# A change to a kernel

A Trainium2 kernel in raw Bass. Each change is traced through the code before it is run; then its result is given, and at the end why.

## The inputs

The reference program's inputs, by name, type and shape:

~~~text
x: float32 [4, 1024, 256]
ctx_1024: float32 [4, 64, 256]
L0_attn_W_qkv: float32 [256, 768]
L0_attn_b_qkv: float32 [768]
L0_attn_W_out: float32 [256, 256]
L0_attn_b_out: float32 [256]
L0_xattn_Wq: float32 [256, 256]
L0_xattn_bq: float32 [256]
L0_xattn_Wk: float32 [256, 256]
L0_xattn_bk: float32 [256]
L0_xattn_Wv: float32 [256, 256]
L0_xattn_bv: float32 [256]
L0_xattn_Wo: float32 [256, 256]
L0_xattn_bo: float32 [256]
L0_ffn_W_fc: float32 [1024, 256]
L0_ffn_ln_w: float32 [1024]
L0_ffn_ln_b: float32 [1024]
L0_ffn_W_proj: float32 [256, 1024]
~~~

## The kernel

This version passes the check below. Parts that the changes do not touch are left out, as marked.

~~~python
from contextlib import ExitStack
import concourse.bass as bass
from concourse import mybir
F32 = mybir.dt.float32
BF16 = mybir.dt.bfloat16
F32R = mybir.dt.float32r
ALU = mybir.AluOpType
ACT = mybir.ActivationFunctionType
AX = mybir.AxisListType
P = 128
B, S, E = 4, 1024, 256
H, D = 16, 16
CTX = 64
F = 1024
T = B * S
CH = 512
NCH = T // CH
BLK = CH // P
KT = E // P
HG = 4
NG = H // HG
# ... lines 22 to 28 stand in the diff
SLOTS_Q = (0, 0, 1)
SLOTS_K = (0, 1, 0)
STRIPS = 2
# ... lines 32 to 38 stand in the diff
ABS_EPS = 1e-6
RING_PHASE = (("s", 2, 0), ("q2", 1, 0), ("s", 3, 0), ("s", 4, 0), ("s", 5, 0), ("s", 6, 0), ("out", 0, 1), ("out", 1, 1),
# ... lines 41 to 43 left out
PHASES = range(-2, NCH + 2)
# ... lines 45 to 62 stand in the diff
    x_v = x.rearrange("(c b p) e -> c p b e", b=BLK, p=P)
    out_v = out.rearrange("(c b p) e -> c p b e", b=BLK, p=P)
    ctx = ExitStack()
    with ctx:
        def sb(name, shape, dt=F32, where=ctx):
            return where.enter_context(nc.sbuf_tensor(name, shape, dt))
        def sem(name):
            return ctx.enter_context(nc.semaphore(name))
        ps = ctx.enter_context(nc.psum_tensor("ps", [P, 8, 512], F32))
        ident = sb("ident", [P, P])
        head_mask = sb("head_mask", [P, 8])
        half_mask = sb("half_mask", [P, 2])
# ... lines 75 to 78 left out
        b_out = sb("b_out", [P, E])
        b_q2 = sb("b_q2", [P, 2])
        b_k2 = sb("b_k2", [P, 2])
        b_v2 = sb("b_v2", [P, E])
        b_o2 = sb("b_o2", [P, E])
        ln_w = sb("ln_w", [P, HT])
        ln_b = sb("ln_b", [P, HT])
# ... lines 86 to 125 stand in the diff
        mt = sb("mt", [PARTS * 16, P], F32, ab)
        ab.close()
        on_raw = sb("on_raw", [P, KT, CH])
        r_raw = sb("r_raw", [P, KT, CH])
        onT = sb("onT", [P, KT, CH])
        x_in = sb("x_in", [P, BLK, E])
# ... lines 132 to 134 left out
        x2 = sb("x2", [P, BLK, E])
        x2_f = sb("x2_f", [P, 2, BLK, E])
        xn_1 = sb("xn_1", [P, BLK, E])
        xn_2 = sb("xn_2", [P, BLK, E])
        xn2T = sb("xn2T", [P, KT, CH])
        xn3T = sb("xn3T", [P, 2, KT, CH])
        q2T = sb("q2T", [P, KT, CH])
        nmx = sb("nmx", [P, 2 * BLK, 8])
        pe_ = sb("pe_", [P, 2 * BLK, CH])
        pT = sb("pT", [P, 2, 4, CH])
        psum = sb("psum", [P, 2 * BLK, 8])
        rsum = sb("rsum", [P, 2 * BLK, 8])
        o2T = sb("o2T", [P, KT, CH])
        gl = sb("gl", [P, 2, F])
        fstats = sb("fstats", [P, 2, 2, 6])
        fmv = sb("fmv", [P, 2, 2])
        fveps = sb("fveps", [P, 2])
        frstd = sb("frstd", [P, 2])
        xhat = sb("xhat", [P, BLK, F])
        fT = sb("fT", [P, 2, 2, CH])
# ... lines 155 to 164 stand in the diff
        rstd_ready = sem("rstd_ready")
        xn_ready = sem("xn_ready")
        tr_done = sem("tr_done")
# ... lines 168 to 174 stand in the diff
        parts_written = sem("parts_written")
# ... lines 176 to 182 stand in the diff
        m_split = sem("m_split")
        m_transposed = sem("m_transposed")
        m_copied = sem("m_copied")
        m_loaded = sem("m_loaded")
        st_done = sem("st_done")
        exp_done = sem("exp_done")
        pv_done = sem("pv_done")
        o_copied = sem("o_copied")
        o_written = sem("o_written")
# ... lines 192 to 244 left out
        block = ctx.enter_context(nc.Block())
        def load_group(queue, b, g, loaded):
            for slots, base, dst in ((SLOTS_Q, 0, Qs[g]), (SLOTS_K, E, Ks[g])):
                for i, part in enumerate(slots):
                    rows = qk_scratch[part, base + g * HG * D:base + (g + 1) * HG * D, bass.ts(b, S)]
                    heads = rows.rearrange("(j r d) t -> r d j t", r=STRIPS, d=D)
# ... lines 251 to 287 stand in the diff
                    row = (j % STRIPS) * STRIP + STACK
                    sp.dma_start(Qs[g][row:row + PARTS, j // STRIPS, qc * CH:(qc + 1) * CH], mt[8 * j:8 * (j + 1), :]).then_inc(m_loaded, 16)
            def sums(scratch, b):
                return scratch[b].rearrange("h c (s q) -> (h c s) q", q=SQ)
            def r_write(b):
                sp.dma_start(sums(r_scratch, b), s_c[:, b, :]).then_inc(r_written, 16)
            def load_o(b, qc):
                sp.dma_start(on_raw[:], o_scratch[b * QC + qc].rearrange("(k p) t -> p k t", p=P)).then_inc(on_loaded, 16)
# ... lines 296 to 307 left out
            def phase_b(b, last):
                for g in range(NG):
                    G = b * NG + g
                    if last and g == 0:
                        sp.wait_ge(o_written, O_WRITES * 2 * NG * (B - 1))
                        for i in range(B - 1):
                            sp.dma_start(s_c[:, i, :], sums(s_scratch, i)).then_inc(s_loaded, 16)
                    m_rows(2 * G + 1, g, 1)
                    if last and g == NG - 1:
                        sp.wait_ge(recip_done, 1)
                        for i in range(B - 1):
                            r_write(i)
                        sp.wait_ge(r_written, 16 * (B - 1))
                        load_o(0, 0)
                        load_xc(0)
                    o_write(G, b, g, 0)
                    if not (last and g == NG - 1):
                        m_rows(2 * G + 2, (g + 1) % NG, 0)
# ... lines 326 to 332 stand in the diff
                sp.dma_start(out_v[c], xo[:]).then_inc(out_written, 16)
            for c in range(NCH):
                if c >= 4:
                    write_out(c - 4)
                if c == 2:
                    sp.wait_ge(recip_done, 2)
                    r_write(B - 1)
                    sp.wait_ge(r_written, 16 * B)
                if c + 1 < NCH:
                    sp.wait_ge(o_normed, c + 1)
                    load_o((c + 1) // QC, (c + 1) % QC)
                    sp.wait_ge(xb_ready, c + 1)
                    load_xc(c + 1)
            for c in range(NCH - 4, NCH):
                write_out(c)
# ... lines 348 to 354 stand in the diff
            pool.memset(msp[:], 0.0).then_inc(const_set, 1)
            pool.wait_ge(const_set, 4)
            def make_rstd(n, par=0):
                pool.wait_ge(mv_ready, n + 1)
# ... lines 359 to 390 stand in the diff
                pool.wait_ge(on_loaded, 16 * (1 + KT) * (c + 1))
                if c:
                    pool.wait_ge(out_done, 2 * c)
                pool.tensor_tensor(onT[:], on_raw[:], r_raw[:], ALU.mult).then_inc(o_normed, 1)
# ... lines 395 to 449 left out
            for c in PHASES:
# ... lines 451 to 464 left out
                    rstd_f(c - 1, blk)
# ... lines 466 to 481 stand in the diff
                    act.wait_ge(tr_done, 2 * c + k + 1)
                    act.activation(xnT_a[:, par, k, :], ps[:, k, :], ACT.Copy).then_inc(xT_copied, 1)
            def part1(c, m):
                act.wait_ge(qk_mm_done, 4 * c + m + 1)
                if m == 0:
# ... lines 487 to 515 stand in the diff
                    act.activation(prob[:, par, h].rearrange("p a q -> p (a q)"),
# ... lines 517 to 544 stand in the diff
                act.wait_ge(t2_done, 2 * c + k + 1)
                if c:
                    act.wait_ge(q2_done, 2 * c)
                act.activation(xn2T[:, k, :], ps[:, BANK["t2", c, k], :], ACT.Copy).then_inc(t2_copied, 1)
            def q2_copy(c, m):
# ... lines 550 to 554 left out
                act.activation(q2T[:, m, :], ps[:, BANK["q2", c, m], :], ACT.Identity,
                               scale=float(D) ** -0.5, bias=b_q2[:, m:m + 1]).then_inc(q2_copied, 1)
# ... lines 557 to 610 left out
            for c in PHASES:
# ... lines 612 to 645 left out
                o2_copy(c, 1)
# ... lines 647 to 654 stand in the diff
                dve.wait_ge(stats_done, n + 1)
                dve.tensor_copy(touch[:], stats[:, par, 0, 0:1])
                for blk in range(BLK):
                    i = dve.bn_aggr(mv[:, par, blk, :], stats[:, par, blk, :])
                i.then_inc(mv_ready, 1)
            def ln_apply(n, src, dst, par=0):
                dve.wait_ge(rstd_ready, n + 1)
                for blk in range(BLK):
                    i = dve.tensor_scalar(dst[:, blk, :], src[:, blk, :], mv[:, par, blk, 0:1], rstd[:, par, blk:blk + 1],
# ... lines 664 to 701 stand in the diff
                reduce_early(3)
                for m in range(4):
                    rest1(c, m)
                    reduce_early(4 + m)
# ... lines 706 to 747 stand in the diff
            reciprocals(0, 0, B - 1)
            dve.wait_ge(c_weights, C_LOADS)
            n = 0
            dve.wait_ge(prep_mm, 1)
            for m in range(KT):
                src = ps[:, 5, m * B * CTX:(m + 1) * B * CTX].rearrange("p (b t) -> p b t", b=B)
# ... lines 754 to 756 left out
            i.then_inc(prep_done, 1)
            n += 1
            dve.tensor_scalar(b_q2[:], b_q2[:], float(D) ** -0.5, None, ALU.mult).then_inc(prep_done, 1)
            n += 1
            for b in range(B):
# ... lines 762 to 769 left out
                i.then_inc(prep_done, 1)
                n += 1
                dve.wait_ge(prep_done, n)
            dve.wait_ge(prep_mm, 4)
            dve.tensor_scalar(thr[:, 0, :], ps[:, 5, 0:2], 1.0 / (E * F), ABS_EPS, ALU.mult, ALU.add).then_inc(prep_done, 1)
            n += 1
            dve.wait_ge(prep_done, n)
            dve.tensor_scalar(thr[:, 1, :], thr[:, 0, :], 0.5, None, ALU.mult)
# ... lines 778 to 787 stand in the diff
                                         scalar=thr[:, 1, i:i + 1], in1=neg,
# ... lines 789 to 796 stand in the diff
            def add_b_f():
                dve.wait_ge(prep_mm, 5)
                dve.tensor_copy(b_f[:], ps[:, 6, 0:E]).then_inc(prep_done, 1)
# ... lines 800 to 982 left out
        def _(pe):
            def mm(o, lhsT, rhs, k, n, **kw):
                return pe.matmul(o, lhsT, rhs, start=(k == 0), stop=(k == n - 1), **kw)
# ... lines 986 to 1002 left out
            def a_qk(c, m, par, first):
                if not first:
                    pe.wait_ge(parts_ready, 4 * c + m - 3)
                for k in range(KT):
                    i = mm(ps[:, 4 + m, :], w_qkv[:, k, m * P:(m + 1) * P], xnT_a[:, par, k, :], k, KT)
                i.then_inc(qk_mm_done, 1)
# ... lines 1009 to 1055 stand in the diff
                                   w_k2[:, k, m * P:(m + 1) * P], ctx_dup[:, k, :, 0, :], k, KT)
                elif n <= 2:
                    for b in (2 * n - 2, 2 * n - 1):
                        for k in range(KT):
                            i = mm(ps[:, 5 + n, (b % 2) * E:(b % 2 + 1) * E],
# ... lines 1061 to 1165 stand in the diff
                if (kind, c, i) in BEFORE:
                    kind0, c0, i0 = BEFORE[kind, c, i]
                    reader, per_chunk = freed[kind0]
                    pe.wait_ge(reader, per_chunk * c0 + i0 + 1)
                return BANK[kind, c, i]
# ... lines 1171 to 1332 left out
    rows = np.arange(P)[:, None]
# ... lines 1334 to 1355 left out
~~~

## The check

Each version is built for the chip and then run in the instruction-level simulator with its race detector on. The run must end, and the outputs must be finite and agree with the reference within bounds. A version can fail by a data race, a semaphore race, a deadlock, NaN or inf, wrong values, a read of memory that it has not written, or a refusal by the build. The simulator fills memory that was never written with NaN and refuses most reads of bytes that still belong to an earlier tile. The race detector takes semaphore waits and drains, with what follows from them, as order. Queue order serves between TensorE's matmuls and transposes, except in the row-tile case below; on another engine it does not order a compute instruction's write after an earlier compute instruction's read, whatever the distance. It also counts as data races, when nothing orders them, two engines on one PSUM bank and 32-partition quadrant, reads included; two matmuls from different row tiles of one tiling mode into one bank and quadrant; and two Pool instructions in which different Q7 cores both read or both write the same 16 partitions, the cores being counted from each operand's start partition. A wait on an engine's compute instruction covers its earlier compute instructions. Most reads of SBUF or PSUM bytes last written under another tensor's name are refused, padding included.

## Change 1, to the kernel above

~~~diff
--- before.py
+++ after.py
@@ -22,7 +22,6 @@
 GROUPS = B * NG
 KB = S // P
 QC = S // CH
-MSLOTS = 66
 UNITS = QC * KB
 MAXT = UNITS * 4
 PARTS = 2
@@ -32,7 +31,9 @@
 STRIP = P // STRIPS
 STACK = len(SLOTS_Q) * D
 ROWS = STACK + PARTS
-GROUP_LOADS = 16 * (2 * len(SLOTS_Q) * STRIPS + 1)
+GROUP_LOADS = 16 * 2 * len(SLOTS_Q) * STRIPS
+VCOL = D + 1
+V_ALL = T // P * H * VCOL
 HT = F // P
 PAIRS = H // 2
 LN_EPS = 1e-5
@@ -45,18 +46,34 @@
 RING = [(kind, c + off, i) for c in PHASES for kind, i, off in RING_PHASE if 0 <= c + off < NCH]
 BANK = {tile: n % 4 for n, tile in enumerate(RING)}
 BEFORE = {tile: RING[n - 4] for n, tile in enumerate(RING) if n >= 4}
-C_LOADS = 16 * (2 * KT + 7 + 9)
+C_LOADS = 16 * (2 * KT + 5 + 9)
+F_LOADS = 16 * 2
 O_WRITES = 16 * (HG + 1)
-EARLY = 4
+EARLY = 3
+EARLY_TILES = 8 * (NCH - EARLY)
+LEAD = 56
+LAST_ROWS = GROUPS * UNITS - 13
+TILES = GROUPS * MAXT
+HALF = MAXT // 2
+HALVES = 2 * GROUPS
 PREP_STEPS = 2 + 2 * B + 2 + 4 + 2
 SQ = QC * CH * H // P
-def max_slot(t):
-    return t + (t >= 8) + (t >= 40)
-M_SLOTS = (41, 8)
+def max_place(t):
+    group, i = divmod(t, MAXT)
+    qc, i = divmod(i, HALF)
+    pair, blk, half, strip = i // 16, i // 4 % 4, i // 2 % 2, i % 2
+    return group, qc, 2 * pair + strip, blk, half
+MAX_RING = []
+for t in range(EARLY_TILES, TILES):
+    if t % HALF == EARLY_TILES % HALF:
+        MAX_RING.append(("rows", t // HALF - 1))
+    MAX_RING.append(("tile", t))
+MAX_RING.append(("rows", HALVES - 1))
+MAX_BANK = {use: 5 + n % 3 for n, use in enumerate(MAX_RING)}
+MAX_BEFORE = {use: MAX_RING[n - 3] for n, use in enumerate(MAX_RING) if n >= 3}
 def build(nc, x, ctxT, wqkv, bqk, bv, wout, bout, wqT, bq2, wkT, bk2, wvT, bv2, woT, bo2,
           wfcT, lnw, lnb, wpT, ident_in, head_mask_in, half_mask_in, out):
     qk_scratch = nc.dram_tensor("qk_scratch", (PARTS, 2 * E, T), F32, kind="Internal").ap()
-    v_scratch = nc.dram_tensor("v_scratch", (B, NG, P, KB, P), F32, kind="Internal").ap()
     o_scratch = nc.dram_tensor("o_scratch", (NCH, E, CH), F32, kind="Internal").ap()
     s_scratch = nc.dram_tensor("s_scratch", (B, H, QC, CH), F32, kind="Internal").ap()
     r_scratch = nc.dram_tensor("r_scratch", (B, H, QC, CH), F32, kind="Internal").ap()
@@ -86,40 +103,39 @@
         w_out = sb("w_out", [P, KT, E])
         w_q2 = sb("w_q2", [P, KT, E])
         w_o2 = sb("w_o2", [P, KT, E])
-        t_fc = sb("t_fc", [P, KT, F])
-        t_p = sb("t_p", [P, HT, E])
+        lb = sb("lb", [P, HT, P])
         b_f = sb("b_f", [P, E])
         s_c = sb("s_c", [P, B, SQ])
         abs_sum = sb("abs_sum", [P, 2])
         thr = sb("thr", [P, 3, 2])
-        kbd = sb("kbd", [P, B, KT * 8 * CTX])
-        vbd = sb("vbd", [P, B, PAIRS, 2 * D])
         touch = sb("touch", [P, 1])
         eps = sb("eps", [P, 4])
         stats = sb("stats", [P, 2, BLK, 6])
         mv = sb("mv", [P, 2, BLK, 2])
         veps = sb("veps", [P, 2, BLK])
         rstd = sb("rstd", [P, 2, BLK])
+        with ExitStack() as a_only:
+            xa = sb("xa", [P, 2, BLK, E], F32, a_only)
+            xn_a = sb("xn_a", [P, BLK, E], F32, a_only)
+            xnT_a = sb("xnT_a", [P, 2, KT, CH], F32, a_only)
+            w_qkv = sb("w_qkv", [P, KT, 3 * E], F32, a_only)
+            parts = sb("parts", [P, 4, PARTS, CH], F32, a_only)
+        t_fc = sb("t_fc", [P, KT, F])
+        t_p = sb("t_p", [P, HT, E])
+        kbd = sb("kbd", [P, B, KT * 8 * CTX])
+        vbd = sb("vbd", [P, B, PAIRS, 2 * D])
         ab = ctx.enter_context(ExitStack())
-        xa = sb("xa", [P, BLK, E], F32, ab)
-        xn_a = sb("xn_a", [P, BLK, E], F32, ab)
-        xnT_a = sb("xnT_a", [P, 2, KT, CH], F32, ab)
-        w_qkv = sb("w_qkv", [P, KT, 3 * E], F32, ab)
+        ot = sb("ot", [P, CH], F32, ab)
+        prob = sb("prob", [P, 2, 2, 2, CH], F32, ab)
+        Qs = [sb(f"Qs{i}", [P, HG // STRIPS, S], F32, ab) for i in range(NG)]
+        Ks = [sb(f"Ks{i}", [P, HG // STRIPS, S], F32, ab) for i in range(NG)]
+        V_all = sb("V_all", [P, V_ALL + D], F32, ab)
         w_fc = sb("w_fc", [P, KT, F], F32, ab)
         w_p = sb("w_p", [P, HT, E], F32, ab)
         w_k2 = sb("w_k2", [P, KT, E], F32, ab)
         w_v2 = sb("w_v2", [P, KT, E], F32, ab)
         ctx_dup = sb("ctx_dup", [P, KT, B, 2, CTX], F32, ab)
         v2b = sb("v2b", [P, E], F32, ab)
-        vx = sb("vx", [P, BLK, H, 32], F32, ab)
-        Qs = [sb(f"Qs{i}", [P, HG // STRIPS, S], F32, ab) for i in range(NG)]
-        Ks = [sb(f"Ks{i}", [P, HG // STRIPS, S], F32, ab) for i in range(NG)]
-        Vs = [sb(f"Vs{i}", [P, KB, P], F32, ab) for i in range(NG)]
-        a_only = ab.enter_context(ExitStack())
-        parts = sb("parts", [P, 4, PARTS, CH], F32, a_only)
-        a_only.close()
-        prob = sb("prob", [P, 2, 2, 2, CH], F32, ab)
-        ot = sb("ot", [P, CH], F32, ab)
         maxes = sb("maxes", [P, 2, 16, 2], F32, ab)
         mrow = sb("mrow", [P, 16], F32, ab)
         msp = sb("msp", [P, P], F32, ab)
@@ -155,10 +171,11 @@
         xo = sb("xo", [P, BLK, E])
         a_weights = sem("a_weights")
         c_weights = sem("c_weights")
+        f_weights = sem("f_weights")
         const_set = sem("const_set")
         ones_set = sem("ones_set")
         abs_summed = sem("abs_summed")
-        x_loaded = sem("x_loaded")
+        x_loaded = [sem(f"x_loaded{i}") for i in range(2)]
         stats_done = sem("stats_done")
         mv_ready = sem("mv_ready")
         veps_done = sem("veps_done")
@@ -168,7 +185,6 @@
         xT_copied = sem("xT_copied")
         v_mm_done = sem("v_mm_done")
         v_copied = sem("v_copied")
-        v_written = sem("v_written")
         qk_mm_done = sem("qk_mm_done")
         part1_done = sem("part1_done")
         parts_ready = sem("parts_ready")
@@ -176,7 +192,7 @@
         prep_mm = sem("prep_mm")
         prep_done = sem("prep_done")
         group_loaded = [sem(f"group_loaded{i}") for i in range(NG)]
-        first_loaded = [sem(f"first_loaded{i}") for i in range(NG - 1)]
+        first_loaded = [sem("first_loaded")]
         max_mm_done = sem("max_mm_done")
         max_reduced = sem("max_reduced")
         m_step = sem("m_step")
@@ -251,37 +267,23 @@
                     for r in range(STRIPS):
                         lo = r * STRIP + i * D
                         queue.dma_start(dst[lo:lo + D, :, :], heads[r]).then_inc(loaded[g], 16)
-            queue.dma_start(Vs[g][:], v_scratch[b, g]).then_inc(loaded[g], 16)
         @block.sync
         def _(sp):
             for n, (t, d) in enumerate(((ident, ident_in), (w_qkv, wqkv.rearrange("(k p) n -> p k n", p=P)),
                                         (b_qk, bqk), (b_v, bv.partition_broadcast(P)))):
                 sp.dma_start(t[:], d).then_inc(a_weights, 16)
-            def phase_a(c, last):
-                b, kb = c // 2, (c % 2) * BLK
-                sp.wait_ge(v_copied, 2 * c + 2)
-                for g in range(NG):
-                    sp.dma_start(v_scratch[b, g, :, bass.ds(kb, BLK), :],
-                                 vx[:, :, g * HG:(g + 1) * HG, :].rearrange("p b h d -> p b (h d)")
-                                 ).then_inc(v_written, 16)
+            def phase_a(c):
                 for m in range(4):
                     sp.wait_ge(parts_ready, 4 * c + m + 1)
                     sp.dma_start(qk_scratch[:, m * P:(m + 1) * P, bass.ts(c, CH)].rearrange("s p t -> p s t"),
                                  parts[:, m]).then_inc(parts_written, 16)
-            phase_a(0, False)
-            with sp.Fori(1, 3) as c:
-                phase_a(c, False)
+            phase_a(0)
+            phase_a(1)
             sp.wait_ge(const_set, 4 + NG)
-            for g in range(3):
-                c = 3 + g
-                sp.wait_ge(v_written, 16 * NG * c)
-                sp.wait_ge(parts_written, 16 * 4 * c)
-                load_group(sp, 0, g, first_loaded)
-                phase_a(c, False)
-            with sp.Fori(6, NCH) as c:
-                phase_a(c, False)
-            sp.wait_ge(v_written, 16 * NG * NCH)
-            sp.wait_ge(parts_written, 16 * 4 * NCH)
+            sp.wait_ge(parts_written, 16 * 4 * 2)
+            load_group(sp, 0, 0, first_loaded)
+            for c in range(2, NCH):
+                phase_a(c)
             def m_rows(f, g, qc):
                 sp.wait_ge(m_copied, f + 1)
                 for j in range(HG):
@@ -326,7 +328,7 @@
                     o_write(G, b, g, 1)
             for b in range(B):
                 phase_b(b, b == B - 1)
-            sp.wait_ge(o_written, O_WRITES * 2 * GROUPS)
+            sp.wait_ge(o_written, O_WRITES * HALVES)
             sp.dma_start(s_c[:, B - 1, :], sums(s_scratch, B - 1)).then_inc(s_loaded, 16)
             def write_out(c):
                 sp.wait_ge(out_added, 2 * c + 2)
@@ -348,7 +350,8 @@
             sp.wait_ge(out_written, 16 * NCH)
         @block.gpsimd
         def _(pool):
-            pool.dma_start(xa[:], x_v[0]).then_inc(x_loaded, 16)
+            pool.dma_start(xa[:, 0], x_v[0]).then_inc(x_loaded[0], 16)
+            pool.dma_start(xa[:, 1], x_v[1]).then_inc(x_loaded[1], 16)
             pool.memset(ones[:], 1.0).then_inc(const_set, 1)
             pool.memset(mhalf[:], -0.5).then_inc(const_set, 1)
             pool.memset(eps[:], LN_EPS).then_inc(const_set, 1)
@@ -359,32 +362,24 @@
                 pool.tensor_tensor(veps[:, par], mv[:, par, :, 1], eps[:], ALU.add).then_inc(veps_done, 1)
                 pool.wait_ge(veps_done, n + 1)
                 pool.tensor_tensor(rstd[:, par], veps[:, par], mhalf[:], ALU.pow).then_inc(rstd_ready, 1)
-            def phase_a(c):
-                make_rstd(c + 1)
-                pool.wait_ge(xn_ready, c + 2)
-                if not (isinstance(c, int) and c == NCH - 2):
-                    pool.dma_start(xa[:], x_v[c + 2]).then_inc(x_loaded, 16)
-            make_rstd(0)
-            pool.wait_ge(xn_ready, 1)
-            pool.dma_start(xa[:], x_v[1]).then_inc(x_loaded, 16)
-            for g in range(NG):
-                pool.wait_ge(const_set, 4 + g)
-                pool.memset(Ks[g][:], 1.0).then_inc(const_set, 1)
-            pool.wait_ge(const_set, 4 + NG)
-            phase_a(0)
-            with pool.Fori(1, NCH - 2) as c:
-                phase_a(c)
-            phase_a(NCH - 2)
-            pool.wait_ge(v_written, 16 * NG * NCH)
+            for c in range(NCH):
+                make_rstd(c)
+                if c == 0:
+                    for g in range(NG):
+                        pool.wait_ge(const_set, 4 + g)
+                        pool.memset(Ks[g][:], 1.0).then_inc(const_set, 1)
+                if c + 2 < NCH:
+                    pool.wait_ge(xn_ready, c + 1)
+                    pool.dma_start(xa[:, c % 2], x_v[c + 2]).then_inc(x_loaded[c % 2], 16)
+                if c == 5:
+                    pool.wait_ge(parts_written, 16 * 4 * 2)
+                    load_group(pool, 0, 1, group_loaded)
+            load_group(pool, 0, 2, group_loaded)
+            load_group(pool, 0, 3, group_loaded)
             pool.wait_ge(parts_written, 16 * 4 * NCH)
-            def phase_b(b, last):
-                for g in range(NG):
-                    if not last or g == 0:
-                        if b or g:
-                            pool.wait_ge(pv_done, UNITS * (b * NG + g))
-                        load_group(pool, b + (g + 3) // NG, (g + 3) % NG, group_loaded)
-            for b in range(B):
-                phase_b(b, b == B - 1)
+            for G in range(GROUPS - NG):
+                pool.wait_ge(pv_done, UNITS * (G + 1))
+                load_group(pool, G // NG + 1, G % NG, group_loaded)
             def normalise(c):
                 if not 0 <= c < NCH:
                     return
@@ -466,16 +461,6 @@
                 x_plus_b(c + 2)
         @block.scalar
         def _(act):
-            for h in range(2):
-                for k in range(KT):
-                    act.dma_start(ctx_dup[:, k, :, h, :],
-                                  ctxT[k * P:(k + 1) * P, :].rearrange("p (b t) -> p b t", b=B)).then_inc(c_weights, 16)
-            for t, d in ((w_out, wout), (w_q2, wqT), (w_k2, wkT), (w_v2, wvT), (w_o2, woT), (w_fc, wfcT), (w_p, wpT)):
-                act.dma_start(t[:], d.rearrange("(k p) n -> p k n", p=P)).then_inc(c_weights, 16)
-            for t, d in ((b_q2, bq2), (b_k2, bk2), (ln_w, lnw), (ln_b, lnb), (head_mask, head_mask_in),
-                         (half_mask, half_mask_in), (b_out, bout.partition_broadcast(P)),
-                         (b_v2, bv2.partition_broadcast(P)), (b_o2, bo2.partition_broadcast(P))):
-                act.dma_start(t[:], d).then_inc(c_weights, 16)
             act.wait_ge(a_weights, 16 * 4)
             def xT_copy(c, par):
                 for k in range(KT):
@@ -487,29 +472,40 @@
                     act.wait_ge(parts_written, 16 * 4 * c)
                 act.activation(parts[:, m, 0, :].bitcast(F32R), ps[:, 4 + m, :], ACT.Identity,
                                bias=b_qk[:, m:m + 1]).then_inc(part1_done, 1)
-            def phase_a(c, par, last=False):
+            def load_f_weights():
+                act.dma_start(w_fc[:], wfcT.rearrange("(k p) n -> p k n", p=P)).then_inc(f_weights, 16)
+                act.dma_start(w_p[:], wpT.rearrange("(k p) n -> p k n", p=P)).then_inc(f_weights, 16)
+            def load_c_weights():
+                for h in range(2):
+                    for k in range(KT):
+                        act.dma_start(ctx_dup[:, k, :, h, :],
+                                      ctxT[k * P:(k + 1) * P, :].rearrange("p (b t) -> p b t", b=B)).then_inc(c_weights, 16)
+                for t, d in ((w_out, wout), (w_q2, wqT), (w_k2, wkT), (w_v2, wvT), (w_o2, woT)):
+                    act.dma_start(t[:], d.rearrange("(k p) n -> p k n", p=P)).then_inc(c_weights, 16)
+                for t, d in ((b_q2, bq2), (b_k2, bk2), (ln_w, lnw), (ln_b, lnb), (head_mask, head_mask_in),
+                             (half_mask, half_mask_in), (b_out, bout.partition_broadcast(P)),
+                             (b_v2, bv2.partition_broadcast(P)), (b_o2, bo2.partition_broadcast(P))):
+                    act.dma_start(t[:], d).then_inc(c_weights, 16)
+            xT_copy(0, 0)
+            for c in range(NCH):
                 part1(c, 0)
-                if not last:
-                    xT_copy(c + 1, 1 - par)
+                if c + 1 < NCH:
+                    xT_copy(c + 1, (c + 1) % 2)
                 for m in range(1, 4):
                     part1(c, m)
-            xT_copy(0, 0)
-            phase_a(0, 0)
-            with act.Fori(1, NCH - 1, 2) as c:
-                phase_a(c, 1)
-                phase_a(c + 1, 0)
-            phase_a(NCH - 1, 1, True)
-            junk = vx[:].rearrange("p b h d -> p (b h d)")
-            act.wait_ge(v_written, 16 * NG * NCH)
-            act.wait_ge(c_weights, C_LOADS)
+                if c == 4:
+                    load_f_weights()
+            load_c_weights()
+            junk = prob[:, 1].rearrange("p h a q -> p (h a q)")
+            act.wait_ge(f_weights, F_LOADS)
             for i, w in enumerate((w_fc, w_p)):
                 act.wait_ge(abs_summed, i)
                 act.activation(junk, w[:].rearrange("p k n -> p (k n)"), ACT.Abs,
                                accum_out=abs_sum[:, i:i + 1]).then_inc(abs_summed, 1)
-            def m_copy(f, qc):
+            def m_copy(f):
                 act.wait_ge(m_transposed, f + 1)
                 act.wait_ge(m_loaded, 16 * HG * f)
-                act.activation(mt[:].bitcast(F32R), ps[0:PARTS * 16, 5 + M_SLOTS[qc] % 3, 0:P], ACT.Copy).then_inc(m_copied, 1)
+                act.activation(mt[:].bitcast(F32R), ps[0:PARTS * 16, MAX_BANK["rows", f], 0:P], ACT.Copy).then_inc(m_copied, 1)
             def exps(U, par):
                 for h in range(2):
                     act.wait_ge(st_done, 2 * U + h + 1)
@@ -517,28 +513,20 @@
                                    ps[:, 2 * h:2 * h + 2, :].rearrange("p a q -> p (a q)"),
                                    ACT.Exp).then_inc(exp_done, 1)
             act.wait_ge(abs_summed, 2)
-            m_copy(0, 0)
+            m_copy(0)
             exps(0, 0)
-            def phase_b(b, last):
-                for g in range(NG):
-                    G = b * NG + g
-                    end = last and g == NG - 1
-                    for s in range(UNITS):
-                        U = G * UNITS + s
-                        if s == 2:
-                            m_copy(2 * G + 1, 1)
-                        if s == 10 and not end:
-                            m_copy(2 * G + 2, 0)
-                        if not (end and s == UNITS - 1):
-                            act.wait_ge(pv_done, U)
-                            exps(U + 1, (s + 1) % 2)
-                        if s % KB == KB - 1:
-                            qc = s // KB
-                            act.wait_ge(pv_done, U + 1)
-                            act.wait_ge(o_written, O_WRITES * (2 * G + qc))
-                            act.activation(ot[:], ps[:, 4, :], ACT.Copy).then_inc(o_copied, 1)
-            for b in range(B):
-                phase_b(b, b == B - 1)
+            for U in range(GROUPS * UNITS):
+                if U % KB == 4 and U // KB + 1 < HALVES - 1:
+                    m_copy(U // KB + 1)
+                if U == LAST_ROWS:
+                    m_copy(HALVES - 1)
+                if U + 1 < GROUPS * UNITS:
+                    act.wait_ge(pv_done, U)
+                    exps(U + 1, (U + 1) % 2)
+                if U % KB == KB - 1:
+                    act.wait_ge(pv_done, U + 1)
+                    act.wait_ge(o_written, O_WRITES * (U // KB))
+                    act.activation(ot[:], ps[:, 4, :], ACT.Copy).then_inc(o_copied, 1)
             def t2_copy(c, k):
                 if not 0 <= c < NCH:
                     return
@@ -647,8 +635,11 @@
                 c_exp(c + 1, 0)
         @block.vector
         def _(dve):
-            dve.memset(vx[:, :, :, D:32], float(E) ** 0.5).then_inc(ones_set, 1)
-            def ln_stats(n, src, par=0):
+            values = V_all[:, 0:V_ALL].rearrange("p (b h d) -> p b h d", b=T // P, h=H)
+            dve.memset(values[:, :, :, D:VCOL], float(E) ** 0.5).then_inc(ones_set, 1)
+            dve.memset(V_all[:, V_ALL:], 0.0).then_inc(ones_set, 1)
+            def ln_stats(n, src):
+                par = 0
                 for blk in range(BLK):
                     i = dve.bn_stats(stats[:, par, blk, :], src[:, blk, :])
                 i.then_inc(stats_done, 1)
@@ -664,38 +655,53 @@
                                           ALU.subtract, ALU.mult)
                 i.then_inc(xn_ready, 1)
             def a_stats(c):
-                dve.wait_ge(x_loaded, 16 * (c + 1))
-                ln_stats(c, xa)
+                dve.wait_ge(x_loaded[c % 2], 16 * (c // 2 + 1))
+                ln_stats(c, xa[:, c % 2])
             def a_apply(c):
                 dve.wait_ge(tr_done, 2 * c)
-                ln_apply(c, xa, xn_a)
+                ln_apply(c, xa[:, c % 2], xn_a)
             def v_copy(c, i):
-                if i == 0:
-                    dve.wait_ge(v_written, 16 * NG * c)
                 dve.wait_ge(v_mm_done, 2 * c + i + 1)
-                dve.tensor_tensor(vx[:, 2 * i:2 * i + 2, :, 0:D],
+                dve.tensor_tensor(values[:, BLK * c + 2 * i:BLK * c + 2 * i + 2, :, 0:D],
                                   ps[:, 2, :].rearrange("p (b h d) -> p b h d", b=2, h=H),
                                   b_v[:].rearrange("p (b h d) -> p b h d", b=1, h=H).broadcast_to([P, 2, H, D]),
                                   ALU.add).then_inc(v_copied, 1)
-            def reduce_tile(G, t, early=False):
-                dve.wait_ge(max_mm_done, MAXT * G + t + 1)
-                qc, i = divmod(t, MAXT // 2)
-                dve.tensor_reduce(maxes[:, qc, i // 2, i % 2:i % 2 + 1], ps[:, 3 if early else 5 + max_slot(t) % 3, :], AX.X,
-                                  ALU.max).then_inc(max_reduced, 1)
+            def reduce_tile(t):
+                dve.wait_ge(max_mm_done, t + 1)
+                group, qc, j, blk, half = max_place(t)
+                dve.tensor_reduce(maxes[:, qc, j * BLK + blk, half:half + 1],
+                                  ps[:, 3 if t < EARLY_TILES else MAX_BANK["tile", t], :], AX.X, ALU.max).then_inc(max_reduced, 1)
+                if t >= HALF and t % HALF < 3:
+                    split_max(t // HALF - 1, t % HALF)
+            def split_max(f, step):
+                qc = f % 2
+                halves = msp[:, 0:PARTS * 16].rearrange("p (j s k) -> p j s k", j=HG, s=PARTS)
+                row = mrow[:].rearrange("p (j k) -> p j k", j=HG)
+                if step == 0:
+                    dve.wait_ge(max_reduced, HALF * (f + 1))
+                    dve.tensor_tensor(mrow[:], maxes[:, qc, :, 0], maxes[:, qc, :, 1], ALU.max).then_inc(m_step, 1)
+                elif step == 1:
+                    dve.wait_ge(m_step, 2 * f + 1)
+                    dve.wait_ge(m_transposed, f)
+                    dve.tensor_scalar(halves[:, :, 0, :].bitcast(F32R), row, -1.0, None, ALU.mult).then_inc(m_step, 1)
+                elif step == 2:
+                    dve.wait_ge(m_step, 2 * f + 2)
+                    dve.scalar_tensor_tensor(out=halves[:, :, 1, :].bitcast(F32R), in0=row, scalar=-1.0, in1=halves[:, :, 0, :],
+                                             op0=ALU.mult, op1=ALU.subtract).then_inc(m_split, 1)
             def rest1(c, m):
                 dve.wait_ge(part1_done, 4 * c + m + 1)
                 dve.scalar_tensor_tensor(out=parts[:, m, 1, :].bitcast(F32R), in0=ps[:, 4 + m, :], scalar=b_qk[:, m:m + 1],
                                          in1=parts[:, m, 0, :], op0=ALU.add, op1=ALU.subtract).then_inc(parts_ready, 1)
-            def phase_a(c, last=False, early=None):
+            def phase_a(c):
                 def reduce_early(k):
-                    if early is not None:
-                        reduce_tile(0, early + k, True)
-                if not last:
+                    if c >= EARLY:
+                        reduce_tile(8 * (c - EARLY) + k)
+                if c + 1 < NCH:
                     a_stats(c + 1)
                 reduce_early(0)
                 v_copy(c, 0)
                 reduce_early(1)
-                if not last:
+                if c + 1 < NCH:
                     a_apply(c + 1)
                 v_copy(c, 1)
                 reduce_early(2)
@@ -706,42 +712,13 @@
             a_stats(0)
             a_apply(0)
             dve.wait_ge(a_weights, 16 * 4)
-            dve.wait_ge(ones_set, 1)
-            phase_a(0)
-            with dve.Fori(1, EARLY) as c:
+            dve.wait_ge(ones_set, 2)
+            for c in range(NCH):
                 phase_a(c)
-            for c in range(EARLY, NCH):
-                phase_a(c, c == NCH - 1, 8 * (c - EARLY))
-            def split_max(f, qc, step):
-                halves = msp[:, 0:PARTS * 16].rearrange("p (j s k) -> p j s k", j=HG, s=PARTS)
-                row = mrow[:].rearrange("p (j k) -> p j k", j=HG)
-                if step == 0:
-                    dve.wait_ge(max_reduced, (MAXT // 2) * (f + 1))
-                    dve.tensor_tensor(mrow[:], maxes[:, qc, :, 0], maxes[:, qc, :, 1], ALU.max).then_inc(m_step, 1)
-                elif step == 1:
-                    dve.wait_ge(m_step, 2 * f + 1)
-                    dve.wait_ge(m_transposed, f)
-                    dve.tensor_scalar(halves[:, :, 0, :].bitcast(F32R), row, -1.0, None, ALU.mult).then_inc(m_step, 1)
-                elif step == 2:
-                    dve.wait_ge(m_step, 2 * f + 2)
-                    dve.scalar_tensor_tensor(out=halves[:, :, 1, :].bitcast(F32R), in0=row, scalar=-1.0, in1=halves[:, :, 0, :],
-                                             op0=ALU.mult, op1=ALU.subtract).then_inc(m_split, 1)
-            def max_pass(G, start=0):
-                for t in range(start, MAXT):
-                    reduce_tile(G, t)
-                    if t % (MAXT // 2) < 3:
-                        if t >= MAXT // 2:
-                            split_max(2 * G, 0, t - MAXT // 2)
-                        else:
-                            split_max(2 * G - 1, 1, t)
-            max_pass(0, MAXT // 2)
-            def phase_b(b, last):
-                for g in range(NG - 1 if last else NG):
-                    max_pass(b * NG + g + 1)
-            for b in range(B):
-                phase_b(b, b == B - 1)
+            for t in range(EARLY_TILES, TILES):
+                reduce_tile(t)
             for step in range(3):
-                split_max(2 * GROUPS - 1, 1, step)
+                split_max(HALVES - 1, step)
             def reciprocals(n, lo, hi):
                 dve.wait_ge(s_loaded, 16 * hi)
                 dve.reciprocal(s_c[:, lo:hi, :], s_c[:, lo:hi, :]).then_inc(recip_done, 1)
@@ -778,10 +755,11 @@
             dve.tensor_scalar(thr[:, 2, :], thr[:, 0, :], -0.5, None, ALU.mult).then_inc(prep_done, 1)
             n += 1
             dve.wait_ge(prep_done, n)
-            neg = vx[:].rearrange("p b h d -> p (b h d)")
+            dve.wait_ge(f_weights, F_LOADS)
+            neg = Ks[0][:].rearrange("p a t -> p (a t)")
             for i, (w, ternary) in enumerate(((w_fc, t_fc), (w_p, t_p))):
                 wf = w[:].rearrange("p k n -> p (k n)")
-                dve.tensor_scalar(neg, wf, thr[:, 2, i:i + 1], None, ALU.is_lt).then_inc(prep_done, 1)
+                dve.tensor_scalar(neg.bitcast(F32R), wf, thr[:, 2, i:i + 1], None, ALU.is_lt).then_inc(prep_done, 1)
                 n += 1
                 dve.wait_ge(prep_done, n)
                 dve.scalar_tensor_tensor(out=ternary[:].rearrange("p k n -> p (k n)").bitcast(F32R), in0=wf,
@@ -789,8 +767,7 @@
                                          op0=ALU.is_gt, op1=ALU.subtract).then_inc(prep_done, 1)
                 n += 1
                 dve.wait_ge(prep_done, n)
-            dve.tensor_tensor(vx[:, 0:2].rearrange("p b h d -> p (b h d)").rearrange("p (t c) -> p t c", t=HT),
-                              ln_b[:, :, None].broadcast_to([P, HT, P]),
+            dve.tensor_tensor(lb[:], ln_b[:, :, None].broadcast_to([P, HT, P]),
                               ones[:, None, :].broadcast_to([P, HT, P]), ALU.mult).then_inc(prep_done, 1)
             n += 1
             assert n == PREP_STEPS - 1
@@ -1009,47 +986,45 @@
             def stack(src, j, rows, cols):
                 lo = (j % STRIPS) * STRIP
                 return src[lo:lo + rows, j // STRIPS, cols].bitcast(F32R)
-            def early_tile(t):
-                j, blk, half = t // 8, (t % 8) // 2, t % 2
-                if t:
-                    pe.wait_ge(max_reduced, t)
-                pe.matmul(ps[:, 3, :], stack(Qs[0], j, STACK, slice(blk * P, (blk + 1) * P)),
-                          stack(Ks[0], j, STACK, slice(half * 512, (half + 1) * 512)),
+            def score_tile(bank, t):
+                group, qc, j, blk, half = max_place(t)
+                g, q0 = group % NG, qc * CH + blk * P
+                pe.matmul(ps[:, bank, :], stack(Qs[g], j, STACK, slice(q0, q0 + P)),
+                          stack(Ks[g], j, STACK, slice(half * 512, (half + 1) * 512)),
                           start=True, stop=True).then_inc(max_mm_done, 1)
-            def phase_a(c, par, last=False, early=None):
+            def phase_a(c):
                 def tile(k):
-                    if early is not None:
-                        early_tile(early + k)
-                first = isinstance(c, int) and c == 0
+                    if c >= EARLY:
+                        t = 8 * (c - EARLY) + k
+                        if t:
+                            pe.wait_ge(max_reduced, t)
+                        score_tile(3, t)
+                par = c % 2
+                if c == EARLY:
+                    pe.wait_ge(first_loaded[0], GROUP_LOADS)
                 tile(0)
                 a_v(c, par, 0)
                 tile(1)
-                a_qk(c, 0, par, first)
+                a_qk(c, 0, par, c == 0)
                 tile(2)
                 a_v(c, par, 1)
-                if not last:
+                if c + 1 < NCH:
                     a_transpose(c + 1)
                 for m in range(1, 4):
                     tile(2 + m)
-                    a_qk(c, m, par, first)
+                    a_qk(c, m, par, c == 0)
                 tile(6)
                 tile(7)
             pe.wait_ge(a_weights, 16 * 4)
             pe.wait_ge(const_set, 4)
             a_transpose(0)
-            phase_a(0, 0)
-            phase_a(1, 1)
-            with pe.Fori(2, EARLY, 2) as c:
-                phase_a(c, 0)
-                phase_a(c + 1, 1)
-            pe.wait_ge(first_loaded[0], GROUP_LOADS)
-            for c in range(EARLY, NCH):
-                phase_a(c, c % 2, c == NCH - 1, 8 * (c - EARLY))
+            for c in range(NCH):
+                phase_a(c)
             def prepare(n):
                 if n == 0:
                     pe.wait_ge(c_weights, C_LOADS)
-                    pe.wait_ge(max_reduced, MAXT * GROUPS)
-                    pe.wait_ge(m_copied, 2 * GROUPS)
+                    pe.wait_ge(max_reduced, TILES)
+                    pe.wait_ge(m_copied, HALVES)
                     for m in range(KT):
                         for k in range(KT):
                             i = mm(ps[:, 5, m * B * CTX:(m + 1) * B * CTX].rearrange("p (b t) -> p b t", b=B),
@@ -1061,105 +1036,77 @@
                                    ctx_dup[:, k, b, :, :].rearrange("p c t -> p (c t)"), w_v2[:, k, :], k, KT)
                 elif n == 4:
                     pe.wait_ge(prep_done, PREP_STEPS - 1)
-                    lb = vx[:, 0:2].rearrange("p b h d -> p (b h d)")
                     for t in range(HT):
-                        i = mm(ps[:, 6, 0:E], lb[:, t * P:(t + 1) * P], t_p[:, t, :], t, HT)
+                        i = mm(ps[:, 6, 0:E], lb[:, t, :], t_p[:, t, :], t, HT)
                 else:
                     pe.wait_ge(abs_summed, 2)
                     pe.wait_ge(prep_done, 1)
                     i = pe.matmul(ps[:, 5, 0:2], ones[:], abs_sum[:], start=True, stop=True)
                 i.then_inc(prep_mm, 1)
-            pe.wait_ge(parts_ready, 4 * NCH)
-            def slot_free(G, k, first):
-                k -= 3
-                if k in M_SLOTS:
-                    f = 2 * G + (0 if k == M_SLOTS[0] else -1)
-                    if not (first and k == M_SLOTS[1]):
-                        pe.wait_ge(m_copied, f + 1)
-                elif k >= 0:
-                    t = [max_slot(t) for t in range(MAXT)].index(k)
-                    pe.wait_ge(max_reduced, MAXT * G + t + 1)
-                elif not first:
-                    pe.wait_ge(max_reduced, MAXT * G + k + 1)
-            def max_tile(G, g, t, first=False):
-                qc, i = divmod(t, MAXT // 2)
-                j, blk, half = i // 8, (i % 8) // 2, i % 2
-                q0 = qc * CH + blk * P
-                slot_free(G, max_slot(t), first)
-                pe.matmul(ps[:, 5 + max_slot(t) % 3, :], stack(Qs[g], j, STACK, slice(q0, q0 + P)),
-                          stack(Ks[g], j, STACK, slice(half * 512, (half + 1) * 512)),
-                          start=True, stop=True).then_inc(max_mm_done, 1)
-            def max_transpose(G, f, qc, last=False):
-                k = M_SLOTS[qc]
-                if last:
-                    pe.wait_ge(max_reduced, MAXT * GROUPS)
-                else:
-                    slot_free(G, k, False)
+            def max_bank(kind, n):
+                if (kind, n) in MAX_BEFORE:
+                    kind0, n0 = MAX_BEFORE[kind, n]
+                    pe.wait_ge(max_reduced if kind0 == "tile" else m_copied, n0 + 1)
+                return MAX_BANK[kind, n]
+            def max_tile(t):
+                if t >= TILES:
+                    return
+                if t % HALF == EARLY_TILES % HALF:
+                    max_transpose(t // HALF - 1)
+                if t % MAXT == 0:
+                    b, g = divmod(t // MAXT, NG)
+                    pe.wait_ge(group_loaded[g], GROUP_LOADS * (b + (g > 0)))
+                score_tile(max_bank("tile", t), t)
+            def max_transpose(f):
+                r = max_bank("rows", f)
                 pe.wait_ge(m_split, f + 1)
-                pe.transpose(ps[:, 5 + k % 3, 0:P], msp[:], ident[:]).then_inc(m_transposed, 1)
-            def scores(U, g, s, h, free=True):
-                qc, kb = divmod(s, KB)
-                if free:
+                pe.transpose(ps[:, r, 0:P], msp[:], ident[:]).then_inc(m_transposed, 1)
+            def scores(U, h):
+                group, s = divmod(U, UNITS)
+                if group == NG * B:
+                    return
+                g, (qc, kb) = group % NG, divmod(s, KB)
+                if kb == 0 and h == 0:
+                    pe.wait_ge(m_loaded, 16 * HG * (U // KB + 1))
+                if U:
                     pe.wait_ge(exp_done, 2 * U + h - 1)
-                for j in (2 * h, 2 * h + 1):
+                for j in ((1, 0), (2, 3))[h]:
                     i = pe.matmul(ps[:, j, :], stack(Ks[g], j, ROWS, slice(kb * P, (kb + 1) * P)),
                                   stack(Qs[g], j, ROWS, slice(qc * CH, (qc + 1) * CH)), start=True, stop=True)
                 i.then_inc(st_done, 1)
-            def values(G, g, U, s):
-                qc, kb = divmod(s, KB)
+            def values(U):
+                group, s = divmod(U, UNITS)
+                b, g = divmod(group, NG)
+                kb = s % KB
                 pe.wait_ge(exp_done, 2 * U + 2)
-                if kb == 0:
-                    pe.wait_ge(o_copied, 2 * G + qc)
+                if kb == 0 and U:
+                    pe.wait_ge(o_copied, U // KB)
                 for j in range(HG):
-                    i = pe.matmul(ps[32 * j:32 * j + 32, 4, :], Vs[g][:, kb, 32 * j:32 * j + 32],
-                                  prob[:, s % 2, j // 2, j % 2, :], start=(kb == 0), stop=(kb == KB - 1))
+                    v = ((b * KB + kb) * H + g * HG + j) * VCOL
+                    i = pe.matmul(ps[32 * j:32 * j + 32, 4, :], V_all[:, v:v + 32],
+                                  prob[:, U % 2, j // 2, j % 2, :], start=(kb == 0), stop=(kb == KB - 1))
                 i.then_inc(pv_done, 1)
-            pe.wait_ge(const_set, 4 + NG)
-            for t in range(MAXT // 2, MAXT):
-                if t == 40:
-                    max_transpose(0, 0, 0)
-                max_tile(0, 0, t, True)
-            pe.wait_ge(m_loaded, 16 * HG)
-            scores(0, 0, 0, 0, False)
-            scores(0, 0, 0, 1, False)
-            def phase_b(b, last):
-                for g in range(NG):
-                    G = b * NG + g
-                    end = last and g == NG - 1
-                    g1 = (g + 1) % NG
-                    for s in range(UNITS):
-                        U = G * UNITS + s
-                        if s == 0 and not end:
-                            if isinstance(b, int) and b == 0 and 1 <= g1 < NG - 1:
-                                pe.wait_ge(first_loaded[g1], GROUP_LOADS)
-                            else:
-                                pe.wait_ge(group_loaded[g1], GROUP_LOADS * (b + (g1 == NG - 1) + (g + 1) // NG))
-                        if s == 2:
-                            max_transpose(G + 1, 2 * G + 1, 1, end)
-                        if s == 10 and not end:
-                            max_transpose(G + 1, 2 * G + 2, 0)
-                        if s == KB - 1:
-                            pe.wait_ge(m_loaded, 16 * HG * (2 * G + 2))
-                        if s == UNITS - 1 and not end:
-                            pe.wait_ge(m_loaded, 16 * HG * (2 * G + 3))
-                        for h in range(2):
-                            if not end:
-                                max_tile(G + 1, g1, 4 * s + h)
-                            if not (end and s == UNITS - 1):
-                                nxt = (g1, 0) if s == UNITS - 1 else (g, s + 1)
-                                scores(U + 1, nxt[0], nxt[1], h)
-                        if not end:
-                            max_tile(G + 1, g1, 4 * s + 2)
-                        values(G, g, U, s)
-                        if end and 3 <= s < 7:
-                            prepare(s - 3)
-                        if not end:
-                            max_tile(G + 1, g1, 4 * s + 3)
-            for b in range(B):
-                phase_b(b, b == B - 1)
-            pe.wait_ge(o_copied, 2 * GROUPS)
-            pe.wait_ge(max_reduced, MAXT * GROUPS)
-            pe.wait_ge(m_copied, 2 * GROUPS)
+            pe.wait_ge(parts_ready, 4 * NCH)
+            for t in range(EARLY_TILES, LEAD):
+                max_tile(t)
+            scores(0, 0)
+            scores(0, 1)
+            for U in range(GROUPS * UNITS):
+                t = LEAD + 4 * U
+                if U == LAST_ROWS:
+                    max_transpose(HALVES - 1)
+                max_tile(t)
+                scores(U + 1, 0)
+                max_tile(t + 1)
+                scores(U + 1, 1)
+                max_tile(t + 2)
+                values(U)
+                if LAST_ROWS < U <= LAST_ROWS + 4:
+                    prepare(U - LAST_ROWS - 1)
+                max_tile(t + 3)
+            pe.wait_ge(o_copied, HALVES)
+            pe.wait_ge(max_reduced, TILES)
+            pe.wait_ge(m_copied, HALVES)
             freed = {"t2": (t2_copied, 2), "q2": (q2_copied, 2), "s": (exp2_done, 8), "pt": (pt_copied, 8), "val": (o2_copied, 2),
                      "o2": (x2_added, 2), "out": (x1_added, 2), "t3": (t3_low, 2)}
             def x_bank(kind, c, i):
~~~

### Trace

1. The diff in order.
 - Constants: MSLOTS goes; GROUP_LOADS becomes 16*2*3*2 = 192; VCOL = 17; V_ALL = 32*16*17 = 8704; C_LOADS loses two loads, F_LOADS = 32; EARLY 4 to 3; EARLY_TILES = 40, LEAD = 56, HALF = 32, TILES = 1024, HALVES = 32, LAST_ROWS = 243.
 - max_place reorders tiles; MAX_RING rotates banks 5 to 7.
 - SBUF: xa doubled, phase A buffers in `a_only`, overlaid by t_fc, t_p, kbd, vbd, ot, prob, Qs; V_all replaces vx, Vs and v_scratch.
 - Semaphores: f_weights new, x_loaded split in two, v_written gone, one first_loaded.
 - SP, Pool, ACT, DVE and PE phases A and B are unrolled and reordered.

2. Overlay layout. `a_only` closes before t_fc is allocated, so later tensors reuse its bytes. Per partition: xa 2*4*256*4 = 8192; xn_a 4096; xnT_a 2*2*512*4 = 8192; w_qkv 2*768*4 = 6144; parts 4*2*512*4 = 16384. Total 43008. Over them: t_fc 8192 [0,8192); t_p 8192 [8192,16384); kbd 4*1024*4 = 16384 [16384,32768); vbd 4*8*32*4 = 4096 [32768,36864); ot 2048 [36864,38912); prob 2*2*2*512*4 = 16384 [38912,55296); Qs0 from 55296. In phase A terms xa is [0,8192), xn_a to 12288, xnT_a to 20480, w_qkv to 26624, parts [26624,43008). So Qs, Ks and V_all lie above 43008 and are clear of phase A. ot and prob overlap parts only.

3. Who writes ot and prob first, and is parts finished? parts is read by SP DMAs counted by parts_written. ACT writes `junk = prob[:, 1]`: bytes from 38912+8192 = 47104, above 43008, so no overlap. `exps(0, 0)` writes prob[:,0] at [38912,47104), overlapping parts[:, 3] ([38912,43008)). ACT waits st_done 1; PE's scores(0,0) waits m_loaded 64, whose DMAs SP issues in m_rows. SP has run phase_a(7), but issue is not completion: nothing printed in SP after that waits parts_written 16*4*8. The pool does: `pool.wait_ge(parts_written, 16 * 4 * NCH)` after its loads of groups 2 and 3. Does the ACT exp depend on that pool wait?

4. ACT's own waits: part1(c) at m 0 waits parts_written 64*c, so for c = 7 it covers chunks 0 to 6. Chunk 7's DMAs are not covered there. Chain to exps(0): m_copy(0) needs m_transposed 1, then m_split 1, then max_reduced 32, which are early tiles, t < 40. PE runs `for t in range(40, 56): max_tile(t)` first. Group 0 only (MAXT 64), so no group_loaded wait. Then scores(0,0) with m_loaded 64. No step requires chunk 7's parts_written.

5. m_rows waits m_copied, then issues DMAs; load order is the diff's context lines. Lines 257-307 include m_rows, with `sp.wait_ge(m_copied, f + 1)`, and the elided lines 296 to 307 may hold o_write and the initial m_rows call with a wait, but that is not shown. The old code had explicit `sp.wait_ge(parts_written, 16 * 4 * NCH)`, which is removed.

6. A second check of the same gap on data: does group 0 need chunk 7? Batch 0 is tokens 0 to 1023, chunks 0 and 1; `parts_written 128` suffices, and load_group(pool, 0, 2) likewise. So nothing in batch 0 forces chunk 7's writes. The DMA read of parts[:, 3] of chunk 7 is issued by SP before m_rows(0), and completion order is not FIFO per issuing engine, per the Trainium skill's DMA page. The m_loaded increments come from later DMAs on that queue: m_rows DMAs write 2 partitions, so they use few engines, and say nothing about the 128-partition copy on the other engines. Thus a read of parts[:,3] and the exp write of prob[:,0] can be unordered.

7. parts_written as a counted wait: partial counts. `sp.wait_ge(parts_written, 128)` after phase_a(0), phase_a(1): exactly 8 DMAs issued, sound. The pool's `parts_written 128` at c == 5 has SP possibly issuing chunk 2's DMAs: part1(2,0) waits parts_written 128, so parts for chunk 2 are not ready until 128 is met. SP also waits 128 before phase_a(2). Closed. Chunk c's count is similarly gated by ACT.

8. x_loaded: xa[:, c%2] reloaded after xn_ready c+1; counts 16*(c//2+1) per semaphore. a_stats(c+1) of the other half waits its own semaphore. xn_ready also covers bn_stats, being earlier DVE work. Closed.

9. first_loaded and group_loaded: PE waits at c == 3 for first_loaded 192. For group 1 (b=0,g=1): 192*(0+1); group 4 (b=1,g=0): group_loaded[0] 192*1. Pool loads G = 0: group 4 into Qs0 after pv_done 16. Max tiles of group 0 precede in PE order. Loads per group: 2*3*2 = 12 DMAs = 192. Correct. The Ks memset precedes: const_set 8 is waited on by SP; Pool loads g = 1 after its own memsets, and parts_written 128 follows SP only by data; the Ks1 memset and the Pool DMA: SP waited const_set 8 only after chunk 1. Pool itself waits const_set 4+g before each memset, so memsets 0 to 2 are covered. Ks3's memset needs const_set 8 before load 3; Pool's later waits of veps_done n+1 on its own tensor_tensor cover earlier Pool instructions, as the check says. Closed.

10. Max ring: tile 40 has 40 % 32 = 8, so rows 0 comes first, bank 5, then tile 40 in 6. Tile 43 reuses bank 5+4%3 = 6 after MAX_RING[1], tile 40: max_reduced 41. Rows use m_copied. The last rows (31): MAX_BEFORE is tile 1021. LAST_ROWS = 243: last tile 1023 is issued at U = 241 (56+964 = 1020 to 1023). split_max(31) follows on DVE. ACT m_copy(31) at U = 243 precedes exps(244). Scores for qc 1 of group 15 need U = 248, m_loaded 64*32. No deadlock. ACT m_copy(U//8+1) at U%8 = 4: m_copy(1) at U=4; rows 1 is before tile 72, at U = 4 in PE, index t = 72 = 56+16. It is issued before scores(5); ACT's exps(4) precede. Fits.

11. V_all: pads read through v+32 reach next heads; last is V_ALL-17+32 = 8704+15, within V_ALL+16. Unwritten later-chunk values are all written by parts_ready 4*NCH on PE (v_copied precedes on DVE). Output rows 17 to 31 are finite excess. `neg` = Ks[0] after pv work ends on group 12, by prep_mm; t_fc then overlays xa, long dead. lb is new, written by DVE before PE reads.

12. Forecast: steps 3 to 6 leave chunk 7's parts DMA read against the exp write to prob[:,0] without a printed order; the pool's wait gates only later group loads. A semaphore-tracking detector reports this on any schedule. Against it stands only the omitted SP region. The forecast is a data race.

Verdict before the run: it fails with a data race (chance of passing: 30 in 100).

### Result

The version failed with a data race.

~~~text
RaceCondition: Single-core race (core 0)
WRITE(prob) without proper synchronization with prior op READ(parts) that updates parts_written to 512, but this WRITE only waited on parts_written >= 448. The prior op is SDMA packets on HWDGE queue of SP (qSPDynamicHW) engines 0,1,2,3,4,5,6,7,8,9,10,11,12,13,14,15 (#47 on engine 0).
Prior Instruction I-133 :  SP DMACopy wait:S[parts_ready]>=32 out=[dt.float32@qk_scratch_set+1576448:[[4096, 128], [2097152, 2], [1, 512]]] in=[dt.float32@parts_set+3072:[[4096, 128], [512, 2], [1, 512]]] queue=qSPDynamicHW mode=Copy oob_is_err=True cce_op=AluOpType.bypass single_packet=False ant_dge_precooked=True  update:S[parts_written]+=16
Current Instruction I-1368 : ACT Activation wait:S[st_done]>=1 out=[dt.float32@prob_set:[[4096, 128], [1, 1024]]] in=[dt.float32@ps_set:[[4096, 128], [1, 1024]], 0, 1, 0] func=ActivationFunctionType.Exp  update:S[exp_done]++1
~~~

## Trying a fix

Steps 3 to 6 found it: parts[:, 3] of chunk 7 raises parts_written to 512; ACT's exp knows 448. Besides that wait, load_o(0, 0) would overwrite live ot and prob through on_raw and r_raw, so both move behind v2b; permanent weights fill their 6144 bytes over parts.

~~~diff
--- before.py
+++ after.py
@@ -101,7 +101,4 @@
         ln_w = sb("ln_w", [P, HT])
         ln_b = sb("ln_b", [P, HT])
-        w_out = sb("w_out", [P, KT, E])
-        w_q2 = sb("w_q2", [P, KT, E])
-        w_o2 = sb("w_o2", [P, KT, E])
         lb = sb("lb", [P, HT, P])
         b_f = sb("b_f", [P, E])
@@ -125,7 +122,8 @@
         kbd = sb("kbd", [P, B, KT * 8 * CTX])
         vbd = sb("vbd", [P, B, PAIRS, 2 * D])
+        w_out = sb("w_out", [P, KT, E])
+        w_q2 = sb("w_q2", [P, KT, E])
+        w_o2 = sb("w_o2", [P, KT, E])
         ab = ctx.enter_context(ExitStack())
-        ot = sb("ot", [P, CH], F32, ab)
-        prob = sb("prob", [P, 2, 2, 2, CH], F32, ab)
         Qs = [sb(f"Qs{i}", [P, HG // STRIPS, S], F32, ab) for i in range(NG)]
         Ks = [sb(f"Ks{i}", [P, HG // STRIPS, S], F32, ab) for i in range(NG)]
@@ -137,4 +135,6 @@
         ctx_dup = sb("ctx_dup", [P, KT, B, 2, CTX], F32, ab)
         v2b = sb("v2b", [P, E], F32, ab)
+        prob = sb("prob", [P, 2, 2, 2, CH], F32, ab)
+        ot = sb("ot", [P, CH], F32, ab)
         maxes = sb("maxes", [P, 2, 16, 2], F32, ab)
         mrow = sb("mrow", [P, 16], F32, ab)
@@ -496,4 +496,5 @@
                 if c == 4:
                     load_f_weights()
+            act.wait_ge(parts_written, 16 * 4 * NCH)
             load_c_weights()
             junk = prob[:, 1].rearrange("p h a q -> p (h a q)")
~~~

The 512 wait orders every chunk's reads of parts before w_out, w_q2 and w_o2 are loaded there. Qs starts at 43008, exactly past parts, and on_raw to x_in then lie over Qs0 and Qs1, dead in the last group. SP needs nothing from ACT after part1, so no cycle arises, and the space total is unchanged. The remaining risk is a left-out phase C tensor that meets Qs3, Ks0, prob or ot too early. Chance of passing: 72 in 100.

The patched version passed the check.

The pass confirms the reported race gone. The reported pair is cured because `prob` no longer shares bytes with `parts`; the new wait on ACT guards the three weight tensors that now lie there. The overlap of `on_raw` and `r_raw` with `ot` and `prob` was never reported, and the load of `r_raw` stands in left-out lines. The moves and the wait were not tested apart. The patched version was not run on a chip. The patch cures the fault but gives up loading the phase C weights beside chunk 7's writes. "SP needs nothing from ACT after part1" is false: `m_rows` waits `m_copied`. Only the counted `parts` DMAs need nothing more from ACT, and that is enough for the new wait to close no cycle.

## Why change 1 failed

The Trainium skill's DMA page decides: only the full increment shows completion, and order on the issuing engine does not. Before the change SP waited `sp.wait_ge(parts_written, 16 * 4 * NCH)` ahead of `m_rows`, so `m_loaded` and `st_done` carried that order to ACT. Pool's wait on the same count gates only what Pool does after it, beginning with the loads of batch 1, and `exps(0, 0)` does not depend on that. A chip could send overwritten `parts` to `qk_scratch`; whether timing hides it is not run.

The trace in hindsight. Step 3 decided it by placing `prob[:,0]` over `parts[:, 3]` and asking who orders the chunk 7 read; steps 4 and 6 hold too.

Step 1 is false where it lists buffers "overlaid by t_fc, t_p, kbd, vbd, ot, prob, Qs": Qs0 starts at 55296, above the phase A end of 43008, so it overlays nothing of phase A. Step 2 has it right. Step 1 also says that phases A and B are unrolled; only phase A had `Fori` loops to unroll, while phase B already ran in Python `range` loops. No step looked at the tensors allocated after `ab.close()`, so the overlap of `on_raw` and `r_raw` with `ot` and `prob` was missed. The patched version moves them apart.

Step 5 left open whether left-out lines 296 to 307 hold a wait; the message settles that ACT carried only 448.

To carry over. When a change drops a wait on one queue while two tensors share bytes, follow what that wait passed on to other engines, and check that every compute write to the later tensor is still ordered after the full completion of the DMA reads of the bytes it shares, for example by its own engine's wait or through a chain of waits on other engines.
